# A change to a kernel

A Trainium2 kernel in raw Bass. Each change is traced through the code before it is run; then its result is given, and at the end why.

## The inputs

From the reference program:

~~~python
kernel_name = 'mk_conv_preact_d2_conv_nhwc256_r4_504b0c'
~~~

The reference program's inputs, by name, type and shape:

~~~text
x: float32 [32, 32, 32, 64]
L0_conv_q: float32 [2, 16]
L0_conv_Wk: float32 [64, 32]
L0_conv_Wv: float32 [64, 32]
L0_conv_Wmlp: float32 [32, 4]
L0_conv_alpha: float32 []
L0_conv_We: float32 [4, 3, 3, 64, 64]
L0_conv_be: float32 [4, 64]
L1_conv_Wr: float32 [64, 16]
L1_conv_br: float32 [16]
L1_conv_gamma: float32 [16]
L1_conv_beta: float32 [16]
L1_conv_mean: float32 [16]
L1_conv_var: float32 [16]
L1_conv_Ws: float32 [16, 144]
L1_conv_bs: float32 [144]
L1_conv_Wi: float32 [64, 64]
L1_conv_bi: float32 [64]
~~~

## The kernel

This version passes the check below. Parts that the changes do not touch are left out, as marked.

~~~python
from contextlib import ExitStack
import numpy as np
import concourse.bass as bass
from concourse import mybir
F32 = mybir.dt.float32
F32R = mybir.dt.float32r
BF16 = mybir.dt.bfloat16
ALU = mybir.AluOpType
ACT = mybir.ActivationFunctionType
AX = mybir.AxisListType
B, H, W, C = 32, 32, 32, 64
S = H * W
NP = B // 2
GP = NP // 2
HW = S // 2
PW = W + 2
PS = PW * PW
K = 4
HEADS, DH = 2, 16
D = HEADS * DH
STEPS = 3
PHASES = 2 * STEPS
TEMP = 1.5
TAPS = 9
CR = 16
G16 = 16
GN_EPS = 1e-5
BN_EPS = 1e-3
PARTS = 3
AR = PARTS * 4 * GP
RR = 98
T = S // 128
CH = 4
PROLOGUE_USES = (
# ... lines 35 to 39 left out
POOLS = (1, 3, 3, 2, 3, 2, 2, 0)
POOL_TAPS = {0: (), 1: (17,), 2: (4, 10), 3: (3, 8, 13)}
LOGITS_TAP = 3
assert sum(POOLS) == GP * HEADS
def slot_uses(j, last=False):
    if last:
        return [(("map", j + 1), 0)] if j < GP - 1 else [(("gn", 4), 2 * TAPS - 1)]
    uses = [(("map", 1), -1), (("scores",), -1)] if j == 0 else [(("map", (j + 1) % GP), 0)]
    first = sum(POOLS[:j])
    uses += [(("spread", (first + m) // HEADS, (first + m) % HEADS), POOL_TAPS[POOLS[j]][m]) for m in range(POOLS[j])]
    if j == GP - 1:
        uses += [(("logits",), LOGITS_TAP)]
    return uses
PHASE_USES = [key for j in range(GP) for key, _ in slot_uses(j)]
LAST_USES = [key for j in range(GP) for key, _ in slot_uses(j, True)]
assert len(PHASE_USES) % 2 == 0
RESIDUAL = [k for j in range(GP) for k in ([j] if j < 2 else [j, GP + j - 2])] + [NP - 2, NP - 1]
class Use:
    def __init__(self, p, key):
        if isinstance(p, int) and p == -1:
            at = PROLOGUE_USES.index(key)
            self.unit, self.before, self.full = at % 2, at // 2, at + 1
        elif isinstance(p, int) and p == PHASES - 1:
            at = len(PROLOGUE_USES) + p * len(PHASE_USES) + LAST_USES.index(key)
            self.unit, self.before, self.full = at % 2, at // 2, at + 1
        else:
            at = len(PROLOGUE_USES) + PHASE_USES.index(key)
            self.unit = at % 2
            self.before = p * (len(PHASE_USES) // 2) + at // 2
            self.full = p * len(PHASE_USES) + at + 1
        self.freed = self.before + 1
class Steps:
    def __init__(self, eng, sem):
        self.eng, self.sem, self.base, self.n = eng, sem, 0, 0
    def start(self, base):
        self.base, self.n = base, 0
    def then(self, instruction):
        self.n += 1
        instruction.then_inc(self.sem, 1)
        self.eng.wait_ge(self.sem, self.base + self.n)
BF16_ONE = 0x3F80
SOFT_STEPS, ROUTE_STEPS = 7, 23
POW_STEP = 3
DIRECT = 4
LO_DVE = (1, 3, 6)
LO_POOL = tuple(t for t in range(TAPS) if t != DIRECT and t not in LO_DVE)
SPLIT = tuple(t for t in range(TAPS) if t != DIRECT)
PRODS = 6
RING = 4
R_AFTER = 5
LAG = 4
assert 2 * TAPS % PRODS == 0 and len(SPLIT) % RING == 0
def build(nc, A, out):
    ctx = ExitStack()
    with ctx:
        def sb(name, shape, dt=F32):
            return ctx.enter_context(nc.sbuf_tensor(name, shape, dt))
        def sem(name):
            return ctx.enter_context(nc.semaphore(name))
        xin = sb("xin", [128, NP, S])
        x = sb("x", [128, NP, S])
        with ExitStack() as routed_only:
            experts = routed_only.enter_context(nc.sbuf_tensor("experts", [128, K, TAPS * C], F32))
            work = routed_only.enter_context(nc.sbuf_tensor("work", [128, S], F32))
            parts = routed_only.enter_context(nc.sbuf_tensor("parts", [AR, 2, S], BF16))
        attn = work[0:AR, :]
        cmp = work[:, 0:3 * GP * K * K].rearrange("p (a i e j) -> p a i e j", a=3, i=GP, e=K)
        sum_sel = sb("sum_sel", [128, TAPS, 128], F32R)
        wse = sb("wse", [RR, TAPS, 128], F32R)
        rstack = sb("rstack", [128, 2, S], F32R)
        comb = sb("comb", [128, TAPS, C])
# ... lines 111 to 118 left out
        tmp32 = main[:, (3 + K) * D:(3 + 2 * K) * D].rearrange("p (n k d) -> p n k d", n=HEADS, k=K)
        spread_sel = sb("spread_sel", [AR, GP * 3, 128], BF16)
        ident = sb("ident", [128, 128])
        pair_avg = sb("pair_avg", [128, 128])
        same_image = sb("same_image", [128, 128])
        wi = sb("wi", [128, 128])
        wr = sb("wr", [128, AR])
        wq8 = sb("wq8", [128, 800])
        wq = sb("wq", [128, HEADS])
        gate = sb("gate", [128, HEADS, K])
        be_s = sb("be_s", [128, K])
        earlier = sb("earlier", [128, K, K])
# ... lines 131 to 133 left out
        one = sb("one", [128, 1])
        mhalf = sb("mhalf", [128, 2 * NP])
        masks = sb("masks", [RR, 4])
        rpar = sb("rpar", [AR, 5])
        rsc = sb("rsc", [AR, 4])
        bi_s = sb("bi_s", [128, 1])
        stats = sb("stats", [128, NP, 2, 6])
        mv = sb("mv", [128, NP, 2])
        gnt = sb("gnt", [128, 4, NP])
        negmean = sb("negmean", [128, NP])
        variance = sb("variance", [128, NP])
        rstd = sb("rstd", [128, NP])
        nmr = sb("nmr", [128, NP])
        soft = sb("soft", [AR, 4])
        pooled = sb("pooled", [128, GP, HEADS])
        zt = sb("zt", [128, 2, GP, K])
        rt = sb("rt", [128, 12, GP, K])
        rs = sb("rs", [128, 6, GP])
        wsel = sb("wsel", [128, GP, K])
        allowed = sb("allowed", [128, 2, GP, K])
        bias = sb("bias", [128, NP])
        xpix = [x[:, GP + n, :].rearrange("p (t c) -> p t c", t=T) for n in range(GP)]
        stage = x[:, 0:3, :].rearrange("p a b -> p (a b)")
        st_sum = stage[:, 0:TAPS * 128]
        st_ws = stage[0:RR, 1152:1152 + TAPS * G16]
        st_exp = stage[0:RR, 1296:1296 + TAPS * C]
        st_bd = stage[0:RR, 1872:1872 + TAPS * 128].rearrange("p (t c) -> p t c", t=TAPS)
        conv = ctx.enter_context(nc.psum_tensor("conv", [128, 2, S], F32))
        att = ctx.enter_context(nc.psum_tensor("att", [128, 2, S], F32))
        consts_in = sem("consts_in")
        late_consts_in = sem("late_consts_in")
        late_setup = sem("late_setup")
        wse_ready = sem("wse_ready")
        pix_in = [sem(f"pix_in{n}") for n in range(GP)]
        turn_consts_in = sem("turn_consts_in")
        pads_in = sem("pads_in")
        variance_ready = sem("variance_ready")
        inverse_ready = sem("inverse_ready")
        zeroed = sem("zeroed")
        setup = sem("setup")
        setup_pool = sem("setup_pool")
        setup_act = sem("setup_act")
        setup_done = sem("setup_done")
        att_full = sem("att_full")
        att_free = [sem("att_free0"), sem("att_free1")]
        second_turned = sem("second_turned")
        second_emptied = sem("second_emptied")
        gn_step = sem("gn_step")
        nmr_ready = sem("nmr_ready")
        x_ready = sem("x_ready")
        soft_step = sem("soft_step")
        negmax_ready = sem("negmax_ready")
        exp_ready = sem("exp_ready")
        parts_ready = sem("parts_ready")
        gated_ready = sem("gated_ready")
        route_step = sem("route_step")
        shifted_ready = sem("shifted_ready")
# ... lines 191 to 199 left out
        conv_full = sem("conv_full")
        x1_step = sem("x1_step")
        mv_ready = sem("mv_ready")
        pads_zeroed = sem("pads_zeroed")
        misc_full = sem("misc_full")
        misc_free = sem("misc_free")
# ... lines 206 to 220 left out
        xn = [flat[:, (6 + n) * S:(7 + n) * S] for n in range(2)]
        r96 = flat[0:AR, 8 * S:9 * S]
        xip = [flat[:, 9 * S + n * PS:9 * S + (n + 1) * PS].rearrange("p (a b) -> p a b", a=PW)
               for n in range(2)]
        fin = flat[:, 12 * S:13 * S]
        pix = [flat[:, (13 + n) * S:(14 + n) * S].rearrange("p (t c) -> p t c", t=T) for n in range(2)]
        def pad_flat(t, n):
            return t[:, n, :, :].rearrange("p a b -> p (a b)")[:, 0:S]
        hi = [pad_flat(t, n) for t in (xa, wa) for n in range(2)]
        lo = [pad_flat(t, n) for t in (xb, wb) for n in range(2)]
        rstk = [rstack[:, n, :] for n in range(2)]
        def prod_slot(s, kk):
            return (s * TAPS + kk) % PRODS
        def img(ap):
            return ap.rearrange("p (a b) -> p a b", a=H)
        def inner(padded, p, s):
            return padded[p, s, 1:H + 1, 1:W + 1]
# ... lines 238 to 240 left out
        def halves():
            return ((h, slice(h * HW, (h + 1) * HW)) for h in range(2))
        CONSTS = [
# ... lines 244 to 258 left out
        LATE_CONSTS = [(st_sum, A["c_sum"]), (st_ws[AR:RR, :], A["bs"].partition_broadcast(2))]
        LATE_CONSTS += [(st_ws[CR * a:CR * a + CR, :], A["Ws"]) for a in range(2 * PARTS)]
        BLOCKS = [(wi[64 * n:64 * n + 64, 64 * n:64 * n + 64], A["Wi"]) for n in range(2)]
        BLOCKS += [(wr[64 * n:64 * n + 64, 32 * a + CR * n:32 * a + CR * n + CR], A["Wr"])
                   for n in range(2) for a in range(PARTS)]
        CONSTS_IN = 16 * (len(CONSTS) + len(BLOCKS))
        ZEROS = 3
        block = ctx.enter_context(nc.Block())
        @block.sync
        def _(eng):
            def load_pair(k, n):
                for m in range(2):
                    eng.dma_start(xpix[n][:, :, 64 * m:64 * m + 64],
                                  A["x"][2 * k + m, :, :].rearrange("(p t) c -> p t c", t=T)).then_inc(pix_in[n], 16)
# ... lines 273 to 279 left out
            for n in range(GP):
                eng.wait_ge(att_full, Use(-1, ("turn", n)).full)
                load_pair(GP + n, n)
            eng.wait_ge(x1_step, RESIDUAL.index(2) + 1)
            for dst, src in LATE_CONSTS:
                eng.dma_start(dst, src).then_inc(late_consts_in, 16)
            def store_pair(k, n, uses):
                eng.wait_ge(misc_free, uses)
                for m in range(2):
                    eng.dma_start(out[2 * k + m, :, :].rearrange("(p t) c -> p t c", t=T),
                                  pix[n][:, :, 64 * m:64 * m + 64]).then_inc(stored[n], 16)
# ... lines 291 to 298 left out
        def _(eng):
            def claim(use):
                if not (isinstance(use.before, int) and use.before == 0):
                    eng.wait_ge(att_free[use.unit], use.before)
# ... lines 303 to 315 left out
            def group_average(p, c, lo_k, hi_k, value):
                use = Use(p, ("gn", c))
                claim(use)
                eng.wait_ge(mv_ready, value)
                nc.tensor.matmul(att[:, use.unit, 0:2 * (hi_k - lo_k)], pair_avg[:, :], mv[:, lo_k:hi_k, :],
                                 start=True, stop=True).then_inc(att_full, 1)
            def scores(p, a, g):
                use = Use(p, ("scores",))
                claim(use)
                prologue = isinstance(a, int) and a == 0
                if not prologue:
                    eng.wait_ge(x_ready, NP)
                for i in range(GP):
                    eng.wait_ge(x_ready, i + 1 if prologue else NP + 2 * GP * (p - 1) + 2 * (i + 1))
                    for h, cols in halves():
                        last = nc.tensor.matmul(att[0:AR, use.unit, cols], wq8[:, AR * i:AR * i + AR],
                                                x[:, g * GP + i, cols], start=(i == 0), stop=(i == GP - 1))
                last.then_inc(att_full, 1)
            def spread(p, a, g, i, n):
                use = Use(p, ("spread", i, n))
                claim(use)
                if i == 0 and n == 0:
                    eng.wait_ge(parts_ready, a + 1)
                for h, cols in halves():
                    last = nc.tensor.matmul(att[:, use.unit, cols], spread_sel[:, 3 * i + n, :], parts[:, g, cols],
                                            start=True, stop=True)
                last.then_inc(att_full, 1)
            def attention_map(p, g, i):
                use = Use(p, ("map", i))
                claim(use)
                for h, cols in halves():
                    last = nc.tensor.matmul(att[:, use.unit, cols], spread_sel[:, 3 * i + 2, :], parts[:, g, cols],
                                            start=True, stop=True)
                last.then_inc(att_full, 1)
            def logits(p, a):
                use = Use(p, ("logits",))
                claim(use)
                eng.wait_ge(gated_ready, a + 1)
                nc.tensor.matmul(att[:, use.unit, 0:GP * K], same_image[:, :],
                                 zt[:, 0, :, :], start=True, stop=True).then_inc(att_full, 1)
# ... lines 356 to 410 left out
            for j in range(GP):
                convolve(PHASES - 1, j, None, (PHASES - 1) % 2, final=True)
            def project(k, s, m, weights, rows):
                if not (isinstance(m, int) and m == 0):
                    eng.wait_ge(misc_free, m)
                eng.wait_ge(xn_ready, k + 1)
                for h, cols in halves():
                    last = nc.tensor.matmul(att[0:rows, 1, cols], weights, xn[s][:, cols], start=True, stop=True)
                last.then_inc(misc_full, 1)
            def turn_back(k, m):
                eng.wait_ge(misc_free, m)
                eng.wait_ge(fin_ready, k + 1)
                cols = fin.rearrange("c (p t) -> c t p", t=T)
                for t in range(T):
                    last = nc.tensor.transpose(att[:, 1, 128 * t:128 * t + 128], cols[:, t, :], ident[:, :])
                last.then_inc(misc_full, 1)
            def expand(k, s, kk):
                e = k * TAPS + kk
                unit = (s * TAPS + kk) % 2
                if kk == 0:
                    eng.wait_ge(rstk_ready, k + 1)
                if not (isinstance(k, int) and k == 0 and kk < 2):
                    eng.wait_ge(prod_ready, e - 1)
                for h, cols in halves():
                    last = nc.tensor.matmul(conv[:, unit, cols], wse[:, kk, :], rstk[s][0:RR, cols],
                                            start=True, stop=True)
                last.then_inc(exp_full, 1)
            def add_up(k, s, kk):
                if kk == 0 and not (isinstance(k, int) and k == 0):
                    eng.wait_ge(fin_ready, k)
                if kk == DIRECT:
                    eng.wait_ge(prod_ready, k * TAPS + kk + 1)
                    passes = [(sum_sel[:, kk, :].bitcast(F32), prod[prod_slot(s, kk)])]
                else:
                    if kk in LO_DVE:
                        eng.wait_ge(lo_dve_ready, k * len(LO_DVE) + LO_DVE.index(kk) + 1)
                    else:
                        eng.wait_ge(lo_pool_ready, k * len(LO_POOL) + LO_POOL.index(kk) + 1)
                    slot = SPLIT.index(kk) % RING
                    passes = [(sum_sel[:, kk, :], hi[slot]), (sum_sel[:, kk, :], lo[slot])]
                for n, (sel, src) in enumerate(passes):
                    for h, cols in halves():
                        last = nc.tensor.matmul(att[:, 0, cols], sel, src[:, cols], start=(kk == 0 and n == 0),
                                                stop=(kk == TAPS - 1 and n == len(passes) - 1))
                last.then_inc(sum_done, 1)
            def involve(k, s, first=False, last=False):
                for kk in range(TAPS):
                    expand(k, s, kk)
                    if kk >= LAG:
                        add_up(k, s, kk - LAG)
                    elif not first:
                        add_up(k - 1, 1 - s, TAPS + kk - LAG)
                    m = 2 if first else 3 * k + 2
                    if kk == LAG - 1 and not last:
                        project(k + 1, 1 - s, m, wi[:, :], 128)
                    if kk == LAG + 1 and not last:
                        project(k + 1, 1 - s, m + 1, wr[:, :], AR)
                    if kk == LAG + 3 and not first:
                        turn_back(k - 1, m if last else m + 2)
            eng.wait_ge(wse_ready, 1)
            project(0, 0, 0, wi[:, :], 128)
            project(0, 0, 1, wr[:, :], AR)
            involve(0, 0, first=True)
            eng.wait_ge(misc_free, 4)
            eng.wait_ge(mv_ready, 2 * NP)
            nc.tensor.matmul(att[:, 1, 0:2 * GP], pair_avg[:, :], mv[:, GP:NP, :], start=True, stop=True)\
                .then_inc(misc_full, 1)
            with eng.Fori(0, GP - 1) as i:
                involve(2 * i + 1, 1)
                involve(2 * i + 2, 0)
            involve(NP - 1, 1, last=True)
            for kk in range(TAPS - LAG, TAPS):
                add_up(NP - 1, 1, kk)
            turn_back(NP - 1, 3 * NP)
        @block.scalar
        def _(eng):
            eng.dma_start(ident[:, :], A["c_ident"]).then_inc(turn_consts_in, 16)
            eng.dma_start(pair_avg[:, :], A["c_pair"]).then_inc(turn_consts_in, 16)
            def softplus():
                eng.wait_ge(setup, 2)
                nc.scalar.activation(sp[:, 1:2], sp[:, 0:1], ACT.Exp, scale=-1.0).then_inc(setup_act, 1)
                eng.wait_ge(setup_act, 1)
                nc.scalar.activation(sp[:, 2:3], sp[:, 1:2], ACT.Ln, bias=one[:, 0:1]).then_inc(setup_act, 1)
            def turned(k):
                if k < GP:
                    use = Use(-1, ("turn", k))
                    eng.wait_ge(att_full, use.full)
                    unit, freed = att[:, use.unit, :], att_free[use.unit]
                else:
                    eng.wait_ge(second_turned, k - GP + 1)
                    unit, freed = conv[:, k % 2, :], second_emptied
                nc.scalar.activation(xin[:, k, :].rearrange("c (p t) -> c p t", t=T),
                                     unit.rearrange("c (t p) -> c p t", t=T), ACT.Copy).then_inc(freed, 1)
            def normalise(c):
                eng.wait_ge(nmr_ready, c + 1)
                for k in range(c * CH, (c + 1) * CH):
                    nc.scalar.activation(x[:, k, :], xin[:, k, :], ACT.Identity, bias=nmr[:, k:k + 1],
                                         scale=rstd[:, k:k + 1]).then_inc(x_ready, 1)
            def exponentials(p, a):
                use = Use(p, ("scores",))
                eng.wait_ge(negmax_ready, a + 1)
                nc.scalar.activation(attn, att[0:AR, use.unit, :], ACT.Exp, bias=soft[:, 1:2],
                                     accum_out=soft[:, 2:3]).then_inc(att_free[use.unit], 1)
            def route_exp(a):
                eng.wait_ge(shifted_ready, a + 1)
                nc.scalar.activation(rt[:, 3, :, :], rt[:, 2, :, :], ACT.Exp, scale=1.0 / TEMP).then_inc(rexp_ready, 1)
            def factor(p, use, q):
                eng.wait_ge(att_full, use.full)
                if not (isinstance(q, int) and q == 0):
                    eng.wait_ge(xlo_ready, 2 * q)
                nc.scalar.activation(xm[:, :], att[:, use.unit, :], ACT.Identity, bias=one[:, 0:1],
                                     scale=gain[:, 0:1]).then_inc(att_free[use.unit], 1)
            def weights_hi(q, s, n):
                if n == 0:
                    eng.wait_ge(comb_step, K * (q + 1))
                for p in (other[n], own[n]):
                    nc.scalar.activation(ws[n][p, s, :, own[n]], comb[own[n], :, :], ACT.Copy).then_inc(whi_ready, 1)
            def x_hi(q, s, n):
                if n == 0:
                    eng.wait_ge(xm_ready, q + 1)
                nc.scalar.activation(inner(xs[n], own[n], s), img(xm[own[n], :]), ACT.Copy).then_inc(xhi_ready, 1)
            def empty_conv(q, n, row, a):
                eng.wait_ge(conv_full, 2 * q + n + 1)
                if n == 0:
                    eng.wait_ge(bias_ready, a + 1)
                nc.scalar.activation(main[other[n], :], conv[own[n], n, :], ACT.Identity,
                                     bias=bias[own[n], bass.ds(row, 1)]).then_inc(main_ready, 1)
            def phase(p, g, attend):
                for j in range(GP):
                    q = p * GP + j
                    s = (j + 1) % 2
                    row = g * GP + j
                    if j == 0:
                        factor(p, Use(p, ("map", 1)), q + 1)
                        weights_hi(q + 1, s, 0)
                        weights_hi(q + 1, s, 1)
                        x_hi(q + 1, s, 0)
                        if attend:
                            exponentials(p, p + 1)
                        x_hi(q + 1, s, 1)
                        empty_conv(q, 0, row, p)
                        empty_conv(q, 1, row, p)
                    elif j < GP - 1:
                        factor(p, Use(p, ("map", j + 1)), q + 1)
                        weights_hi(q + 1, s, 0)
                        x_hi(q + 1, s, 0)
                        empty_conv(q, 0, row, p)
                        weights_hi(q + 1, s, 1)
                        x_hi(q + 1, s, 1)
                        empty_conv(q, 1, row, p)
                    elif attend:
                        factor(p, Use(p, ("map", 0)), q + 1)
                        x_hi(q + 1, s, 0)
                        route_exp(p + 1)
                        empty_conv(q, 0, row, p)
                        x_hi(q + 1, s, 1)
                        empty_conv(q, 1, row, p)
                        weights_hi(q + 1, s, 0)
                        weights_hi(q + 1, s, 1)
                    else:
                        empty_conv(q, 0, row, p)
                        empty_conv(q, 1, row, p)
            for k in range(CH):
                turned(k)
            normalise(0)
            for k in range(CH, GP):
                turned(k)
            softplus()
            normalise(1)
            exponentials(-1, 0)
            for k in range(GP, GP + CH):
                turned(k)
            normalise(2)
            for k in range(GP + CH, NP):
                turned(k)
            route_exp(0)
            eng.wait_ge(setup_done, 1)
            eng.wait_ge(pads_in, 4)
            factor(-1, Use(-1, ("map", 0)), 0)
            for n in range(2):
                weights_hi(0, 0, n)
                x_hi(0, 0, n)
            normalise(3)
            with eng.Fori(0, PHASES - 1) as p:
                g = eng.snap(p % 2)
                phase(p, g, True)
            phase(PHASES - 1, (PHASES - 1) % 2, False)
            eng.wait_ge(nmr_ready, 5)
            eng.wait_ge(pads_zeroed, 4)
            def normalise2(k, s):
                nc.scalar.activation(xn[s], xin[:, k, :], ACT.Identity, bias=nmr[:, bass.ds(k, 1)],
                                     scale=rstd[:, bass.ds(k, 1)]).then_inc(xn_ready, 1)
            def empty_xi(s, m):
                eng.wait_ge(misc_full, m + 1)
                nc.scalar.activation(xip[s][:, 1:H + 1, 1:W + 1], img(att[:, 1, :]), ACT.Identity, bias=bi_s[:, 0:1])\
                    .then_inc(misc_free, 1)
            def empty_r(k, s, m):
                eng.wait_ge(misc_full, m + 1)
                if not (isinstance(k, int) and k == 0):
                    eng.wait_ge(rstk_ready, k)
                nc.scalar.activation(r96, att[0:AR, 1, :], ACT.Relu, bias=rsc[:, 3:4], scale=rsc[:, 1:2])\
                    .then_inc(misc_free, 1)
                eng.wait_ge(misc_free, m + 1)
                nc.scalar.activation(rstk[s][0:AR, :], r96, ACT.Copy).then_inc(rhi_ready, 1)
            def split_prod(k, s, kk, first):
                n = SPLIT.index(kk)
                eng.wait_ge(prod_ready, k * TAPS + kk + 1)
                if not (first and n < RING):
                    eng.wait_ge(sum_done, (k if n >= RING else k - 1) * TAPS + SPLIT[n - RING] + 1)
                nc.scalar.activation(hi[n % RING], prod[prod_slot(s, kk)], ACT.Copy).then_inc(hi_ready, 1)
            def empty_pix(k, s, m):
                eng.wait_ge(misc_full, m + 1)
                if not (isinstance(k, int) and k < 2):
                    eng.wait_ge(stored[s], (k - s) * 16)
                nc.scalar.activation(pix[s], att[:, 1, :].rearrange("p (t c) -> p t c", t=T), ACT.Copy)\
                    .then_inc(misc_free, 1)
            def involve(k, s, first=False, last=False):
                m = 2 if first else 3 * k + 2
                if not last:
                    normalise2(k + 1, 1 - s)
                for kk in range(TAPS):
                    if kk != DIRECT:
                        split_prod(k, s, kk, first)
                    if kk == 4 and not last:
                        empty_xi(1 - s, m)
                    if kk == 6 and not last:
                        empty_r(k + 1, 1 - s, m + 1)
                    if kk == 8 and not first:
                        empty_pix(k - 1, 1 - s, m if last else m + 2)
# ... lines 640 to 652 left out
        def _(eng):
# ... lines 654 to 659 left out
            def group_norm(src, lo_k, hi_k, full, freed):
                n = hi_k - lo_k
                avg = src.rearrange("p (k s) -> p k s", s=2)
                rows = mv[:, lo_k:hi_k, :]
                eng.wait_ge(full[0], full[1])
                gn.then(v.tensor_scalar(negmean[:, lo_k:hi_k], avg[:, :, 0], -1.0, None, ALU.mult))
                v.tensor_scalar(gnt[:, 1, 0:n], avg[:, :, 1], GN_EPS, None, ALU.add).then_inc(freed[0], 1)
                eng.wait_ge(freed[0], freed[1])
                gn.then(v.tensor_tensor(gnt[:, 2, 0:n], rows[:, :, 0], negmean[:, lo_k:hi_k], ALU.add))
                gn.then(v.tensor_tensor(gnt[:, 3, 0:n], gnt[:, 2, 0:n], gnt[:, 2, 0:n], ALU.mult))
                v.tensor_tensor(variance[:, lo_k:hi_k], gnt[:, 3, 0:n], gnt[:, 1, 0:n], ALU.add)\
                    .then_inc(variance_ready, 1)
            so = Steps(eng, soft_step)
            def row_max(p, a):
                use = Use(p, ("scores",))
                so.start(SOFT_STEPS * a)
                eng.wait_ge(att_full, use.full)
                so.then(v.tensor_reduce(soft[:, 0:1], att[0:AR, use.unit, :], AX.X, ALU.max))
                v.tensor_scalar(soft[:, 1:2], soft[:, 0:1], -1.0, None, ALU.mult).then_inc(negmax_ready, 1)
            def softmax(p, a, g):
                use = Use(p, ("scores",))
                eng.wait_ge(att_free[use.unit], use.freed)
                so.then(v.reciprocal(soft[:, 3:4], soft[:, 2:3]))
                so.then(v.tensor_scalar(attn, attn, soft[:, 3:4], None, ALU.mult))
                so.then(v.tensor_copy(parts[:, g, :], attn))
                so.then(v.tensor_tensor(attn, attn, parts[:, g, :], ALU.subtract))
                so.then(v.tensor_copy(parts[32:64, g, :], attn[32:64, :]))
                so.then(v.tensor_copy(parts[64:AR, g, :], attn[64:AR, :]))
                assert so.n == SOFT_STEPS
                v.tensor_tensor(parts[64:AR, g, :], attn[64:AR, :], parts[64:AR, g, :], ALU.subtract)\
                    .then_inc(parts_ready, 1)
            def pool(p, a, g, i, n):
                use = Use(p, ("spread", i, n))
                if i == 0 and n == 0:
                    eng.wait_ge(parts_ready, a + 1)
                else:
                    before = Use(p, ("spread", i - 1 + n, 1 - n))
                    eng.wait_ge(att_free[before.unit], before.freed)
                eng.wait_ge(att_full, use.full)
                v.scalar_tensor_tensor(work[:, :], att[:, use.unit, :], 1.0, x[:, g * GP + i, :], ALU.mult, ALU.mult,
                                       accum_out=pooled[:, i, n:n + 1]).then_inc(att_free[use.unit], 1)
            def bc(ap, axis, shape):
                return ap.unsqueeze(axis).to_broadcast(shape)
            r = Steps(eng, route_step)
            sh = [128, GP, K]
            def gated(p, a):
                r.start(ROUTE_STEPS * a)
                for n in range(HEADS):
                    use = Use(p, ("spread", GP - 1, n))
                    eng.wait_ge(att_free[use.unit], use.freed)
                for n in range(HEADS):
                    r.then(v.tensor_tensor(zt[:, n, :, :], bc(pooled[:, :, n], 2, sh), bc(gate[:, n, :], 1, sh), ALU.mult))
                v.tensor_tensor(zt[:, 0, :, :], zt[:, 0, :, :], zt[:, 1, :, :], ALU.add).then_inc(gated_ready, 1)
            def route(p, a, g):
                use = Use(p, ("logits",))
                eng.wait_ge(att_full, use.full)
                ok = allowed[:, g, :, :]
                v.tensor_tensor(rt[:, 0, :, :], att[:, use.unit, 0:GP * K].rearrange("p (i k) -> p i k", k=K), ok,
                                ALU.mult).then_inc(att_free[use.unit], 1)
                eng.wait_ge(att_free[use.unit], use.freed)
                r.then(v.tensor_scalar(rt[:, 1, :, :], ok, -1.0, 1e9, ALU.add, ALU.mult))
# ... lines 721 to 748 left out
                v.tensor_reduce(bias[:, bass.ds(g * GP, GP)] if not isinstance(g, int) else bias[:, g * GP:(g + 1) * GP],
                                rt[:, 10, :, :], AX.X, ALU.add).then_inc(bias_ready, 1)
            def modulate(p, g, i, q):
                use = Use(p, ("map", i))
                eng.wait_ge(att_free[use.unit], use.freed)
                v.tensor_tensor(xm[:, :], xm[:, :], x[:, g * GP + i, :], ALU.mult).then_inc(xm_ready, 1)
            def combine(i, q):
                if not (isinstance(q, int) and q == 0):
                    eng.wait_ge(wlo_ready, 2 * q)
                cflat = comb[:, :, :].rearrange("p a b -> p (a b)")
                v.tensor_scalar(cflat, experts[:, 0, :], wsel[:, i, 0:1], None, ALU.mult).then_inc(comb_step, 1)
                for e in range(1, K):
                    eng.wait_ge(comb_step, K * q + e)
                    v.scalar_tensor_tensor(cflat, experts[:, e, :], wsel[:, i, e:e + 1], cflat, ALU.mult, ALU.add)\
                        .then_inc(comb_step, 1)
            def add_lo(q, n, row):
                eng.wait_ge(main_ready, 2 * q + n + 1)
                v.tensor_tensor(x[own[n], row, :], main[other[n], :], conv[other[n], n, :], ALU.add)\
                    .then_inc(x_ready, 1)
            def channel_stats(k):
                for n in range(2):
                    gn.then(v.bn_stats(stats[:, k, n, :], xin[:, k, n * HW:(n + 1) * HW]))
                v.bn_aggr(mv[:, k, :], stats[:, k, :, :]).then_inc(mv_ready, 1)
            def turned_stats(k):
                if k < GP:
                    use = Use(-1, ("turn", k))
                    eng.wait_ge(att_free[use.unit], use.freed)
                else:
                    eng.wait_ge(second_emptied, k - GP + 1)
                channel_stats(k)
            def chunk_norm(c):
                use = Use(-1, ("gn", c))
                group_norm(att[:, use.unit, 0:2 * CH], CH * c, CH * c + CH, (att_full, use.full),
                           (att_free[use.unit], use.freed))
            def residual(n):
                k = RESIDUAL[n]
                eng.wait_ge(x_ready, NP + 2 * GP * (PHASES - 1) + (2 * (k - GP + 1) if k >= GP else 0))
                v.tensor_tensor(xin[:, k, :], xin[:, k, :], x[:, k, :], ALU.add).then_inc(x1_step, 1)
                eng.wait_ge(x1_step, n + 1)
                channel_stats(k)
            def constants_ready():
# ... lines 790 to 795 left out
                st.then(v.tensor_tensor(tmp32[:, 0:2, 0, :], wk_s[:, :].rearrange("p (n d) -> p n d", n=HEADS),
                                        q_s[:, :].rearrange("p (n d) -> p n d", n=HEADS), ALU.mult))
                st.then(v.tensor_reduce(wq[:, :], tmp32[:, 0:2, 0, :], AX.X, ALU.add))
                for part in range(PARTS):
                    for n in range(2):
                        p = slice(64 * n, 64 * n + 64)
                        dst = wq8[p, :].rearrange("p (i r) -> p i r", r=AR + 4)[:, :, 32 * part + 2 * n:32 * part + 2 * n + 2]
                        st.then(v.tensor_scalar(dst, wq[p, :].unsqueeze(1).to_broadcast([64, GP, HEADS]),
                                                DH ** -0.5, None, ALU.mult))
                st.then(v.tensor_tensor(
                    tmp32[:, :, :, :],
                    wv_s[:, :].rearrange("p (n d) -> p n d", n=HEADS).unsqueeze(2).to_broadcast([128, HEADS, K, DH]),
                    wm_s[:, :].rearrange("p (n d k) -> p n k d", n=HEADS, d=DH), ALU.mult))
                st.then(v.tensor_reduce(gate[:, :, :], tmp32[:, :, :, :], AX.X, ALU.add))
                eng.wait_ge(setup_pool, 2)
                st.then(v.tensor_tensor(rsc[:, 1:2], rsc[:, 2:3], rpar[:, 1:2], ALU.mult))
                st.then(v.tensor_tensor(rsc[:, 2:3], rpar[:, 0:1], rpar[:, 3:4], ALU.subtract))
                st.then(v.scalar_tensor_tensor(rsc[:, 3:4], rsc[:, 2:3], rsc[:, 1:2], rpar[:, 2:3], ALU.mult, ALU.add))
                eng.wait_ge(setup_act, 2)
                st.then(v.tensor_scalar(sp[:, 3:4], alpha[:, :], 0.0, sp[:, 2:3], ALU.max, ALU.add))
                st.then(v.tensor_scalar(gain[:, :], sp[:, 3:4], float(S) / HEADS, None, ALU.mult))
                v.memset(allowed[:, :, :, :], 1.0).then_inc(setup_done, 1)
            gn.start(0)
# ... lines 819 to 836 left out
            def phase(p, g, ng, attend):
                for j in range(GP):
                    q = p * GP + j
                    row = g * GP + j
                    pools = [key for key, _ in slot_uses(j) if attend and key[0] == "spread"]
                    if j == 0:
                        combine(1, q + 1)
                    if j == GP - 1 and attend:
                        gated(p, p + 1)
                        modulate(p, ng, 0, q + 1)
                        route(p, p + 1, ng)
                        combine(0, q + 1)
                    elif j < GP - 1:
                        modulate(p, g, j + 1, q + 1)
                    if j == 0:
                        if attend:
                            row_max(p, p + 1)
                            softmax(p, p + 1, ng)
                        add_lo(q, 0, row)
                        combine(2, q + 2)
                        for key in pools:
                            pool(p, p + 1, ng, key[1], key[2])
                    else:
                        for key in pools[:1]:
                            pool(p, p + 1, ng, key[1], key[2])
                        add_lo(q, 0, row)
                        for key in pools[1:2]:
                            pool(p, p + 1, ng, key[1], key[2])
                        if j < GP - 2:
                            combine(j + 2, q + 2)
                        for key in pools[2:]:
                            pool(p, p + 1, ng, key[1], key[2])
                    if not attend:
                        residual(RESIDUAL.index(j))
                        if j >= 2:
                            residual(RESIDUAL.index(j) + 1)
                    add_lo(q, 1, row)
            with eng.Fori(0, PHASES - 1) as p:
                g = eng.snap(p % 2)
                ng = eng.snap((p + 1) % 2)
                phase(p, g, ng, True)
            phase(PHASES - 1, (PHASES - 1) % 2, None, False)
            late = Steps(eng, late_setup)
            eng.wait_ge(late_consts_in, 16 * len(LATE_CONSTS))
            late.then(v.tensor_copy(sum_sel[:, :, :].rearrange("p a b -> p (a b)"), st_sum))
            late.then(v.tensor_copy(
                st_exp.rearrange("p (g j t) -> p g j t", g=G16, j=C // G16),
                st_ws.rearrange("p (g t) -> p g t", g=G16).unsqueeze(2).to_broadcast([RR, G16, C // G16, TAPS])))
            for n in range(2):
                late.then(v.tensor_scalar(st_bd[:, :, 64 * n:64 * n + 64], st_exp.rearrange("p (t c) -> p t c", t=TAPS),
                                        masks[:, n:n + 1], None, ALU.mult))
            hi_of = wse[:, :, :].rearrange("p a b -> p (a b)")
            bd = st_bd.rearrange("p t c -> p (t c)")
            late.then(v.tensor_copy(hi_of, bd))
            late.then(v.tensor_tensor(bd, bd, hi_of.bitcast(F32), ALU.subtract))
            late.then(v.tensor_scalar(bd, bd, masks[:, 2:3], None, ALU.mult))
            v.scalar_tensor_tensor(hi_of, hi_of.bitcast(F32), masks[:, 3:4], bd, ALU.mult, ALU.add).then_inc(wse_ready, 1)
            use = Use(PHASES - 1, ("gn", 4))
            group_norm(att[:, use.unit, 0:2 * GP], 0, GP, (att_full, use.full), (att_free[use.unit], use.freed))
            for n in range(2):
                v.memset(xip[n], 0.0).then_inc(pads_zeroed, 1)
                v.memset(rstk[n][AR:RR, :].bitcast(F32), 1.0).then_inc(pads_zeroed, 1)
            residual(NP - 2)
            residual(NP - 1)
            def product(k, s, kk, first, second):
                e = k * TAPS + kk
                unit = (s * TAPS + kk) % 2
                kh, kw = divmod(kk, 3)
                eng.wait_ge(exp_full, e + 1)
                if kk == 0:
                    eng.wait_ge(misc_free, 1 if first else 3 if second else 3 * k)
                old = (kk - PRODS) % TAPS
                before = k if kk >= PRODS else k - 1
                if not (first and kk < PRODS):
                    if old == DIRECT:
                        eng.wait_ge(sum_done, before * TAPS + old + 1)
                    elif old in LO_POOL:
                        eng.wait_ge(lo_pool_ready, before * len(LO_POOL) + LO_POOL.index(old) + 1)
                    else:
                        eng.wait_ge(lo_dve_ready, before * len(LO_DVE) + LO_DVE.index(old) + 1)
                v.tensor_tensor(img(prod[prod_slot(s, kk)]), img(conv[:, unit, :]), xip[s][:, kh:kh + H, kw:kw + W], ALU.mult)\
                    .then_inc(prod_ready, 1)
            def split_lo(k, s, kk):
                slot = SPLIT.index(kk) % RING
                eng.wait_ge(hi_ready, k * len(SPLIT) + SPLIT.index(kk) + 1)
                v.tensor_tensor(lo[slot], prod[prod_slot(s, kk)], hi[slot].bitcast(F32), ALU.subtract).then_inc(lo_dve_ready, 1)
            def finish(k, m):
                eng.wait_ge(sum_done, TAPS * (k + 1))
                if m is not None:
                    eng.wait_ge(misc_full, m)
                v.tensor_tensor(fin, att[:, 0, :], xin[:, k, :], ALU.add).then_inc(fin_ready, 1)
            def involve(k, s, first=False, second=False):
                for kk in range(TAPS):
                    product(k, s, kk, first, second)
                    if kk - 2 in LO_DVE:
                        split_lo(k, s, kk - 2)
                    if kk == LAG - 1 and not first:
                        finish(k - 1, None if second else 3 * k + 2)
            involve(0, 0, first=True)
            group_norm(att[:, 1, 0:2 * GP], GP, NP, (misc_full, 5), (misc_free, 5))
# ... lines 937 to 944 left out
        def _(eng):
# ... lines 946 to 951 left out
            def inverse_root(c, lo_k, hi_k):
                n = hi_k - lo_k
                eng.wait_ge(variance_ready, c + 1)
                v.tensor_tensor(rstd[:, lo_k:hi_k], variance[:, lo_k:hi_k], mhalf[:, 0:n], ALU.pow)\
                    .then_inc(inverse_ready, 1)
                eng.wait_ge(inverse_ready, c + 1)
                v.tensor_tensor(nmr[:, lo_k:hi_k], negmean[:, lo_k:hi_k], rstd[:, lo_k:hi_k], ALU.mult)\
                    .then_inc(nmr_ready, 1)
            def split_lo(q, s, x_first=False):
                if isinstance(q, int) and q == 0:
                    eng.wait_ge(nmr_ready, 3)
                steps = [("x", 0), ("x", 1), ("w", 0), ("w", 1)] if x_first else [("w", 0), ("x", 0), ("w", 1), ("x", 1)]
                for what, n in steps:
                    if what == "w":
                        eng.wait_ge(whi_ready, 4 * q + 2 * n + 2)
                        v.tensor_tensor(ws[n][own[n], s, :, other[n]], comb[own[n], :, :],
                                        ws[n][own[n], s, :, own[n]].bitcast(F32), ALU.subtract).then_inc(wlo_ready, 1)
                        eng.wait_ge(wlo_ready, 2 * q + n + 1)
                    else:
                        eng.wait_ge(xhi_ready, 2 * q + n + 1)
                        v.tensor_tensor(inner(xs[n], other[n], s), img(xm[own[n], :]),
                                        inner(xs[n], own[n], s).bitcast(F32), ALU.subtract).then_inc(xlo_ready, 1)
                        eng.wait_ge(xlo_ready, 2 * q + n + 1)
            for c in range(2):
                inverse_root(c, CH * c, CH * c + CH)
            eng.wait_ge(setup, POW_STEP)
            eng.wait_ge(nmr_ready, 2)
            v.tensor_tensor(rsc[:, 2:3], rsc[:, 0:1], mhalf[0:AR, 0:1], ALU.pow).then_inc(setup_pool, 1)
            eng.wait_ge(setup_pool, 2)
            inverse_root(2, 2 * CH, 3 * CH)
            split_lo(0, 0)
            inverse_root(3, 3 * CH, NP)
            with eng.Fori(0, PHASES - 1) as p:
                for j in range(GP):
                    split_lo(p * GP + j + 1, (j + 1) % 2, x_first=(j == GP - 1))
            for j in range(GP - 1):
                split_lo((PHASES - 1) * GP + j + 1, (j + 1) % 2)
            eng.wait_ge(xlo_ready, 2 * PHASES * GP)
            inverse_root(4, 0, GP)
            def r_lo(k, s):
                if isinstance(k, int) and k == 0:
                    eng.wait_ge(nmr_ready, 5)
                else:
                    eng.wait_ge(lo_pool_ready, (k - 1) * len(LO_POOL) + LO_POOL.index(R_AFTER) + 1)
                eng.wait_ge(rhi_ready, k + 1)
                v.tensor_tensor(rstk[s][32:64, :], r96[32:64, :], rstk[s][32:64, :].bitcast(F32), ALU.subtract)\
                    .then_inc(rstk_ready, 1)
                eng.wait_ge(rstk_ready, k + 1)
            def involve(k, s, last=False):
                for kk in range(TAPS):
                    if kk in LO_POOL:
                        slot = SPLIT.index(kk) % RING
                        eng.wait_ge(hi_ready, k * len(SPLIT) + SPLIT.index(kk) + 1)
                        v.tensor_tensor(lo[slot], prod[prod_slot(s, kk)], hi[slot].bitcast(F32), ALU.subtract)\
                            .then_inc(lo_pool_ready, 1)
                    if kk == R_AFTER and not last:
                        r_lo(k + 1, 1 - s)
            r_lo(0, 0)
            involve(0, 0)
            eng.wait_ge(rstk_ready, 2)
            inverse_root(5, GP, NP)
            involve(1, 1)
            with eng.Fori(1, GP - 1) as i:
# ... lines 1015 to 1018 left out
def constants():
    rows = np.arange(AR)
    spread = np.zeros((AR, GP, 3, 128), np.float32)
    for i in range(GP):
        for image in range(2):
# ... lines 1024 to 1029 left out
    for t in range(TAPS):
        for c in range(C):
            for image in range(2):
                total[64 * image + c, t, 64 * image + (t * C + c) // TAPS] = 1
    row = np.arange(RR)
    low = ((row >= 64) & (row < 96)) | (row == 97)
    masks = np.stack([(row % 32 < CR) | (row >= AR), (row % 32 >= CR) | (row >= AR), low, ~low], 1).astype(np.float32)
    return {
        "c_spread": spread.reshape(AR, -1).astype(np.uint16) * np.uint16(BF16_ONE),
        "c_ident": np.eye(128, dtype=np.float32),
        "c_pair": np.where(ch[:, None] // 2 == ch // 2, 0.5, 0).astype(np.float32),
        "c_same": (ch[:, None] // 64 == ch // 64).astype(np.float32),
        "c_sum": total.reshape(128, -1),
        "c_masks": masks,
        "c_earlier": np.tril(np.ones((K, K), np.float32), -1).reshape(1, -1)[0],
    }
def kernel(**inputs):
# ... lines 1047 to 1049 left out
    arrays = {
# ... lines 1051 to 1054 left out
        "rpar": np.ascontiguousarray(np.tile(np.stack(
# ... lines 1056 to 1061 left out
    A = {n: nc.dram_tensor("in_" + n, v.shape, mybir.dt.from_np(v.dtype), kind="ExternalInput").ap()
         for n, v in arrays.items()}
    out = nc.dram_tensor("out", (B, S, C), F32, kind="ExternalOutput").ap()
# ... lines 1065 to 1068 left out
~~~

## The check

Each version is built for the chip and then run in the instruction-level simulator with its race detector on. The run must end, and the outputs must be finite and agree with the reference within bounds. A version can fail by a data race, a semaphore race, a deadlock, NaN or inf, wrong values, a read of memory that it has not written, or a refusal by the build. The simulator fills memory that was never written with NaN and refuses most reads of bytes that still belong to an earlier tile.

## Change 1, to the kernel above

~~~diff
--- before.py
+++ after.py
@@ -78,7 +78,7 @@
         instruction.then_inc(self.sem, 1)
         self.eng.wait_ge(self.sem, self.base + self.n)
 BF16_ONE = 0x3F80
-SOFT_STEPS, ROUTE_STEPS = 7, 23
+SOFT_STEPS, ROUTE_STEPS, LATE_STEPS = 7, 23, 5
 POW_STEP = 3
 DIRECT = 4
 LO_DVE = (1, 3, 6)
@@ -163,6 +163,7 @@
         consts_in = sem("consts_in")
         late_consts_in = sem("late_consts_in")
         late_setup = sem("late_setup")
+        late_lo = sem("late_lo")
         wse_ready = sem("wse_ready")
         pix_in = [sem(f"pix_in{n}") for n in range(GP)]
         turn_consts_in = sem("turn_consts_in")
@@ -468,6 +469,7 @@
                     if kk == LAG + 3 and not first:
                         turn_back(k - 1, m if last else m + 2)
             eng.wait_ge(wse_ready, 1)
+            eng.wait_ge(late_setup, LATE_STEPS)
             project(0, 0, 0, wi[:, :], 128)
             project(0, 0, 1, wr[:, :], AR)
             involve(0, 0, first=True)
@@ -535,6 +537,18 @@
                     eng.wait_ge(bias_ready, a + 1)
                 nc.scalar.activation(main[other[n], :], conv[own[n], n, :], ACT.Identity,
                                      bias=bias[own[n], bass.ds(row, 1)]).then_inc(main_ready, 1)
+            def expanded_weights():
+                late = Steps(eng, late_setup)
+                eng.wait_ge(late_consts_in, 16 * len(LATE_CONSTS))
+                late.then(nc.scalar.activation(
+                    st_exp.rearrange("p (g j t) -> p g j t", g=G16, j=C // G16),
+                    st_ws.rearrange("p (g t) -> p g t", g=G16).unsqueeze(2).to_broadcast([RR, G16, C // G16, TAPS]), ACT.Copy))
+                for n in range(2):
+                    late.then(nc.scalar.activation(st_bd[:, :, 64 * n:64 * n + 64], st_exp.rearrange("p (t c) -> p t c", t=TAPS),
+                                                   ACT.Identity, scale=masks[:, n:n + 1]))
+                late.then(nc.scalar.activation(wse[:, :, :], st_bd, ACT.Copy))
+                late.then(nc.scalar.activation(sum_sel[:, :, :].rearrange("p a b -> p (a b)"), st_sum, ACT.Copy))
+                assert late.n == LATE_STEPS
             def phase(p, g, attend):
                 for j in range(GP):
                     q = p * GP + j
@@ -568,6 +582,7 @@
                         weights_hi(q + 1, s, 0)
                         weights_hi(q + 1, s, 1)
                     else:
+                        expanded_weights()
                         empty_conv(q, 0, row, p)
                         empty_conv(q, 1, row, p)
             for k in range(CH):
@@ -859,6 +874,8 @@
                     else:
                         for key in pools[:1]:
                             pool(p, p + 1, ng, key[1], key[2])
+                        if not attend:
+                            residual(RESIDUAL.index(j))
                         add_lo(q, 0, row)
                         for key in pools[1:2]:
                             pool(p, p + 1, ng, key[1], key[2])
@@ -866,36 +883,22 @@
                             combine(j + 2, q + 2)
                         for key in pools[2:]:
                             pool(p, p + 1, ng, key[1], key[2])
-                    if not attend:
-                        residual(RESIDUAL.index(j))
-                        if j >= 2:
-                            residual(RESIDUAL.index(j) + 1)
+                    if not attend and j == 0:
+                        residual(0)
+                    if not attend and j >= 2:
+                        residual(RESIDUAL.index(j) + 1)
                     add_lo(q, 1, row)
             with eng.Fori(0, PHASES - 1) as p:
                 g = eng.snap(p % 2)
                 ng = eng.snap((p + 1) % 2)
                 phase(p, g, ng, True)
             phase(PHASES - 1, (PHASES - 1) % 2, None, False)
-            late = Steps(eng, late_setup)
-            eng.wait_ge(late_consts_in, 16 * len(LATE_CONSTS))
-            late.then(v.tensor_copy(sum_sel[:, :, :].rearrange("p a b -> p (a b)"), st_sum))
-            late.then(v.tensor_copy(
-                st_exp.rearrange("p (g j t) -> p g j t", g=G16, j=C // G16),
-                st_ws.rearrange("p (g t) -> p g t", g=G16).unsqueeze(2).to_broadcast([RR, G16, C // G16, TAPS])))
-            for n in range(2):
-                late.then(v.tensor_scalar(st_bd[:, :, 64 * n:64 * n + 64], st_exp.rearrange("p (t c) -> p t c", t=TAPS),
-                                        masks[:, n:n + 1], None, ALU.mult))
-            hi_of = wse[:, :, :].rearrange("p a b -> p (a b)")
-            bd = st_bd.rearrange("p t c -> p (t c)")
-            late.then(v.tensor_copy(hi_of, bd))
-            late.then(v.tensor_tensor(bd, bd, hi_of.bitcast(F32), ALU.subtract))
-            late.then(v.tensor_scalar(bd, bd, masks[:, 2:3], None, ALU.mult))
-            v.scalar_tensor_tensor(hi_of, hi_of.bitcast(F32), masks[:, 3:4], bd, ALU.mult, ALU.add).then_inc(wse_ready, 1)
             use = Use(PHASES - 1, ("gn", 4))
             group_norm(att[:, use.unit, 0:2 * GP], 0, GP, (att_full, use.full), (att_free[use.unit], use.freed))
-            for n in range(2):
-                v.memset(xip[n], 0.0).then_inc(pads_zeroed, 1)
-                v.memset(rstk[n][AR:RR, :].bitcast(F32), 1.0).then_inc(pads_zeroed, 1)
+            eng.wait_ge(late_lo, 2)
+            hi_of = wse[:, :, :].rearrange("p a b -> p (a b)")
+            v.scalar_tensor_tensor(hi_of, hi_of.bitcast(F32), masks[:, 3:4], st_bd.rearrange("p t c -> p (t c)"),
+                                   ALU.mult, ALU.add).then_inc(wse_ready, 1)
             residual(NP - 2)
             residual(NP - 1)
             def product(k, s, kk, first, second):
@@ -987,6 +990,18 @@
             for j in range(GP - 1):
                 split_lo((PHASES - 1) * GP + j + 1, (j + 1) % 2)
             eng.wait_ge(xlo_ready, 2 * PHASES * GP)
+            eng.wait_ge(late_setup, LATE_STEPS - 1)
+            bd = st_bd.rearrange("p t c -> p (t c)")
+            v.tensor_tensor(bd, bd, wse[:, :, :].rearrange("p a b -> p (a b)").bitcast(F32), ALU.subtract).then_inc(late_lo, 1)
+            eng.wait_ge(late_lo, 1)
+            v.tensor_scalar(bd, bd, masks[:, 2:3], None, ALU.mult).then_inc(late_lo, 1)
+            eng.wait_ge(late_lo, 2)
+            eng.wait_ge(x1_step, RESIDUAL.index(GP + 3) + 1)
+            for n in range(2):
+                v.memset(xip[n], 0.0).then_inc(pads_zeroed, 1)
+                eng.wait_ge(pads_zeroed, 2 * n + 1)
+                v.memset(rstk[n][AR:RR, :].bitcast(F32), 1.0).then_inc(pads_zeroed, 1)
+                eng.wait_ge(pads_zeroed, 2 * n + 2)
             inverse_root(4, 0, GP)
             def r_lo(k, s):
                 if isinstance(k, int) and k == 0:
~~~

### Trace

1. Hunks in order.
 - Constant `LATE_STEPS = 5`, and semaphore `late_lo`.
 - PE gains `eng.wait_ge(late_setup, LATE_STEPS)` before `project(0, ...)`.
 - ACT gains `expanded_weights()`. It reads `st_ws`, `st_sum` and `masks`, writes `st_exp`, `st_bd`, `wse` and `sum_sel`, and increments `late_setup`. It is called at j = 7 of the phase without attention.
 - DVE moves `residual(RESIDUAL.index(j))` ahead of `add_lo(q, 0, row)` for j ≥ 1.
 - DVE loses the late-weights block and the four memsets. It gains a wait on `late_lo` 2 before the final `scalar_tensor_tensor` on `wse`.
 - Pool gains the subtract and mask on `st_bd`, a wait on `x1_step`, and the memsets of `xip` and `rstk` rows 96:98.

2. Sizes first. GP = 8, NP = 16, AR = 96, RR = 98. `RESIDUAL` is 0, 1, 2, 8, 3, 9, 4, 10, 5, 11, 6, 12, 7, 13, 14, 15. The step count in `expanded_weights` is 1 + 2 + 1 + 1 = 5, so its assert holds. The call sits in the `else` after `elif attend`. It is traced once, for p = 5, j = 7, outside the `Fori`.

3. Is the residual sequence still in index order? At j = 0, `residual(0)`. At j = 1, index 1. At j = 2, index 2 before `add_lo(q, 0)` and index 3 after it. At j = 7, indices 12 and 13. Then 14 and 15. So `eng.wait_ge(x1_step, n + 1)` and the `gn` step values keep their order. The first-of-pair residuses are rows k = 0..7, needing `x_ready` 16 + 80 = 96, which the first five phases deliver. The second ones, k = 8 + j - 2, need 2(j - 1) more, given by the additions through slot j - 2. Each wait is met by earlier DVE instructions, so the move adds no cycle.

4. Can ACT wait for ever on `late_consts_in`? Sync issues those loads after `x1_step` ≥ `RESIDUAL.index(2) + 1` = 3, reached by DVE at j = 2. At that point DVE needs only ACT work from slots before j = 7. The loads and the ACT steps behind them overwrite x rows 0 to 2, whose residual reads are indices 0, 1 and 2. Phase 5 has g = 1, so `modulate` and `add_lo` touch rows 8 to 15. The wait in sync closes both questions.

5. Who wrote each operand that ACT now reads? `st_ws` rows 0:96 come from six copies of 16 rows and rows 96:98 from `bs`; `st_sum` is the other load. Each ACT step is followed by the wait inside `Steps.then`, so st_exp → st_bd → wse are ordered. `masks` is a new name on ACT. Its load is in left-out lines; ACT has waited on `setup` and `setup_done`, which DVE raises during constant setup (`constants_ready` is partly left out). No printed line leaves it unordered.

6. Are the ACT operands legal? The Trainium skill's ScalarE page gives scale as an immediate or a per-partition pointer; `masks[:, n:n + 1]` is [98, 1]. The broadcast input has shape [98, 16, 4, 9], matching the output. Stage ends at 1872 + 1152 = 3024 of 3072 columns. Outputs are in SBUF.

7. What lies under `wse` and `sum_sel`? `routed_only` closes before they are allocated. The freed bytes per partition are experts 4·576·4 = 9216, work 4096, parts 2·1024·2 = 4096, total 17408. The next tensors take 4608 + 4608 + 8192 = 17408. So `sum_sel` and `wse` plausibly lie on `experts`, and `rstack` on `work` and `parts`. Writing `wse` earlier is therefore a serious suspicion: is `experts` still read by `combine`?

8. The last `combine` is at j = 5, `combine(7, q + 2)` with index 47. At j = 6 ACT runs `weights_hi(47, s, 0)`, which waits `comb_step` ≥ 4·48 = 192, the last increment of that combine. ACT reaches j = 7 after it, so every read of `experts` is complete. PE's last attention map reads `parts`; ACT's `factor` at j = 6 waited on its `att_full`. The early write closes under either order of the overlay.

9. Pool's part. `eng.wait_ge(late_setup, LATE_STEPS - 1)` = 4 covers both st_bd writes and the wse copy that reads st_bd. The fifth step touches only `sum_sel` and `st_sum`. The subtract and mask are separated by `late_lo` 1 and finished at 2, in place over SBUF. No PSUM is involved. DVE waits `late_lo` 2 before its final read of st_bd and rewrite of wse, so Pool's read of wse is finished too. The arithmetic is masks3·hi + masks2·(bd − hi), the removed block's formula.

10. The memsets. The definition of `flat` is left out; its offsets fit an overlay of x: `xip` covers 9216 to 11528, rows 9, 10 and part of 11. Pool waits `x1_step` ≥ `RESIDUAL.index(11) + 1` = 10, covering residuals of rows 9 (index 3), 10 (index 5) and 11 (index 9). `modulate` and `add_lo` on those rows precede them on DVE. `rstk` rows 96:98 may overlap `work`, last written by DVE before phase 5, so the same wait covers it. `parts` uses only 96 partitions.

11. Readers of the memsets: ACT waits `pads_zeroed` 4, now from one engine; DVE's `product` waits `misc_free`, raised by ACT afterwards; PE reads `rstk` after `rstk_ready` from Pool itself. Pool waits after each memset.

12. Is there a loop among DVE, Pool and ACT? DVE's group norm precedes its `late_lo` wait and raises `variance_ready` 5 first. Pool needs ACT step 4 and `x1_step` 10, both earlier than that. ACT then waits `nmr_ready` 5 from Pool. The graph runs forward. The PE average's `mv_ready` value is in left-out lines, but residual 12 now comes earlier and 13 is unmoved.

13. PE's first `expand` writes `conv` without a wait for kk < 2. `wse_ready` still follows the last `add_lo(q, 1, row)` on DVE, which waited `main_ready`, so both conv readers are done. `add_up` reads `sum_sel` after `late_setup` 5. DVE's `product`, which overwrites the stage bytes, waits `exp_full`, behind the same PE wait, so ACT's read of `st_sum` is complete.

14. Weighing: no fault was found. The riskiest new access is ACT's write of `wse` and `sum_sel` over `experts` during the last phase; `eng.wait_ge(comb_step, K * (q + 1))` closes it. Remaining doubt lies in left-out allocation lines and in the builder's view of the moved operations. The forecast is a pass.

Verdict before the run: it passes the check (chance of passing: 86 in 100).

### Result

The version passed the check.

## Why change 1 passed

A near version failed with a data race:

~~~text
RaceCondition: Serialization hazard (Pool instruction with Q7 core 6 writing SBUF partitions 96-111 then Pool instruction with Q7 core 0 writing SBUF partitions 96-111): the earlier instruction is Pool instruction #215 and engine Pool is only synchronized with Pool instructions through #214 when the current instruction issues; two Q7 cores both reading, or both writing, the same 16 SBUF partitions at the same time can corrupt data and hang the Pool engine (seen on trn2 hardware). Make the Pool engine wait for the earlier instruction's completion before it issues the current one.
Earlier instruction:
[cut]
~~~

From that version to this one:

~~~diff
--- before.py
+++ after.py
@@ -1000,6 +1000,7 @@
             for n in range(2):
                 v.memset(xip[n], 0.0).then_inc(pads_zeroed, 1)
+                eng.wait_ge(pads_zeroed, 2 * n + 1)
                 v.memset(rstk[n][AR:RR, :].bitcast(F32), 1.0).then_inc(pads_zeroed, 1)
-            eng.wait_ge(pads_zeroed, 4)
+                eng.wait_ge(pads_zeroed, 2 * n + 2)
             inverse_root(4, 0, GP)
             def r_lo(k, s):
~~~

The place most likely to break is the pair of memsets that the change moves to Pool. `v.memset(xip[n], 0.0)` starts at partition 0, so Q7 core 6 writes partitions 96-111. `v.memset(rstk[n][AR:RR, :].bitcast(F32), 1.0)` starts at `AR` = 96, and cores are counted from the operand's start partition, so core 0 writes there.

The message supplies the rule: two Q7 cores must not both read, or both write, the same 16 SBUF partitions at the same time. The Trainium skill's GPSIMD page adds that consecutive Pool instructions are no barrier between cores.

`eng.wait_ge(pads_zeroed, 2 * n + 1)` holds the second memset until the first completes. `eng.wait_ge(pads_zeroed, 2 * n + 2)` does the same before the next `xip` memset and before `inverse_root(4, 0, GP)`. `pads_zeroed` thus passes 1, 2, 3, 4, each awaited.

The near version waited only once, for 4, after all four memsets. Its message has core 6 writing, then core 0, with Pool instruction #215 unawaited. That matches `xip` followed by `rstk`, likely n = 0, as the message names no buffers. The reverse pair, `rstk[0]` then `xip[1]`, was equally unawaited there; no run reports it. In the kernel before the change these memsets ran on the Vector engine, without Q7 cores.

On a chip. No chip run of this version is shown, and a pass in the simulator leaves that open.

The trace in hindsight. The deciding place is step 11: "Pool waits after each memset" is true and names the line that matters, but only while discussing readers. The two cores on partitions 96-111 are not mentioned, and step 14 ranks the `experts` overlay as riskiest instead.

Step 10 is false at "rows 9 (index 3), 10 (index 5)". In `RESIDUAL`, row 9 has index 5 and row 10 index 7; index 3 is row 8. Row 11 at index 9 is right, so the wait for 10 still covers all three.

Step 13's "without a wait for kk < 2" is loose: at `kk == 0` `expand` waits on `rstk_ready`, and only the `prod_ready` wait is skipped.

Steps 5, 7, 10, 12 and 13 lean partly on what is not printed: the `masks` load, how the allocator reuses freed bytes, `flat`, the `mv_ready` value and the place of `prod`. The pass settles these doubts for the simulator only.

To carry over. When memsets or other work move to Pool, count each operand's Q7 cores from its start partition, and check that a completion wait separates neighbouring instructions whose different cores touch the same 16 partitions.
